# A change to a kernel

A Trainium2 kernel in raw Bass. Each change is traced through the code before it is run; then its result is given, and at the end why.

## The inputs

From the reference program:

~~~python
kernel_name = 'mk_seq_preln_d1_jaxref_r4_5c19c4'
~~~

The reference program's inputs, by name, type and shape:

~~~text
L0_attn_x: float32 [16, 512, 512]
L0_attn_Wq: float32 [256, 512]
L0_attn_Wk: float32 [256, 512]
L0_attn_Wv: float32 [512, 512]
L0_attn_Wog: float32 [512, 512]
L0_attn_Wig: float32 [8, 512]
L0_attn_big: float32 [8]
L0_attn_Wfg: float32 [8, 512]
L0_attn_bfg: float32 [8]
L0_attn_gamma: float32 [8, 64]
L0_attn_Wout: float32 [512, 512]
L0_ffn_w1: float32 [2048, 512]
L0_ffn_b1: float32 [2048]
L0_ffn_w2: float32 [512, 2048]
L0_ffn_b2: float32 [512]
~~~

## The kernel

This version passes the check below. Parts that the changes do not touch are left out, as marked.

~~~python
from contextlib import ExitStack
import concourse.bass as bass
from concourse import mybir
F32 = mybir.dt.float32
F16 = mybir.dt.float16
I32 = mybir.dt.int32
ALU = mybir.AluOpType
ACT = mybir.ActivationFunctionType
AX = mybir.AxisListType
RMAX = bass.bass_isa.ReduceOp.max
RADD = bass.bass_isa.ReduceOp.add
P = 128
# ... lines 13 to 16 left out
X_SCALE = 2.0 ** 11
# ... lines 18 to 20 left out
HI, LO = 0, 1
def at(b, per, k):
    return b * per + k
class Chain:
    def __init__(self, b, per):
        self.b, self.per, self.n = b, per, 0
    def next(self):
        self.n += 1
        assert self.n <= self.per, self.n
        return at(self.b, self.per, self.n)
DVE_L, DVE_A = 3, 6 + 4 + 4 * 5 + 4 + 2
POOL_A = 4
def block_program(nc, x, Wq, Wk, Wv, Wog, Wig, big, Wfg, bfg, gamma, Wout, w1, b1, w2, b2, out):
    B, S, D = x.shape
    QK, DV_ALL = Wq.shape[0], Wv.shape[0]
    NH, DHV = gamma.shape
    DQ = QK // NH
    FF = w1.shape[0]
    T = S // P
    KD = D // P
    NF = FF // P
# ... lines 42 to 44 left out
    GATE_F = 32
    GROWS = GATE_F + NH
    ROW_C, ROW_EM, ROW_G = range(3)
    STACK = 2 * 32 + NH
    UNITS = FF * D // (P * D)
    LATE = S - P
    G_V, G_QK, G_O, G_OUT = range(4)
    C_V, C_QK, C_O, C_OUT = (g * D for g in range(4))
    W_GATE, W_V, W_QK, W_O, W_OUT, W_GELU, GAMMA = range(7)
    EARLY, LATER = slice(W_GATE, W_QK), slice(W_QK, GAMMA)
    assert (T, KD, HG, QK, DV_ALL) == (4, 4, 2, 256, D)
# ... lines 56 to 62 stand in the diff
    U_T2 = -KD
    PF_USES = NF + T
    U_GT, U_U, U_H = 0, 1, T
# ... lines 66 to 68 left out
    with ExitStack() as ctx:
        def sb(name, shape, dt=F32):
            return ctx.enter_context(nc.sbuf_tensor(name, shape, dt))
        def pb(name):
            return ctx.enter_context(nc.psum_tensor(name, [P, 2, 512], F32))
        def sem(name):
            return ctx.enter_context(nc.semaphore(name))
        wT = sb("wT", [P, 2, KD, 4 * D], F16)
        wgT = sb("wgT", [P, KD, 2, P // 2], F16)
        w1T = sb("w1T", [P, KD, FF], F16)
        w2T = sb("w2T", [P, NF, D], F16)
        b1c = sb("b1c", [P, NF])
        b2r = sb("b2r", [P, D])
        gate_bias = sb("gate_bias", [GROWS, 1])
# ... lines 83 to 90 left out
        floor2 = sb("floor2", [P, 6])
        wscale = sb("wscale", [P, 6])
        winv = sb("winv", [P, 6])
# ... lines 94 to 101 stand in the diff
        xT = sb("xT", [P, 2, T, KD, P], F16)
        hoT = sb("hoT", [P, T, 2, KD, P], F16)
        x2T = sb("x2T", [P, 2, T, KD, P], F16)
# ... lines 105 to 109 left out
        sig = sb("sig", [P, T, D])
        dec = sb("dec", [P, NH, S])
# ... lines 112 to 114 left out
        gT = sb("gT", [P, 2, NF, S], F16)
        stack = sb("stack", [STACK, S])
        gtok = sb("gtok", [P, T, 3, NH])
# ... lines 118 to 123 stand in the diff
        cent = [kT[:, i, :] for i in range(2)]
        head_parts = [qT[:, i, :].bitcast(F16).rearrange("p (a d) -> p a d", a=2) for i in range(2)]
        square = ktok[:, 0:2, :]
# ... lines 127 to 129 left out
        def qst(b):
            return xres[:, :, :].bitcast(F16).rearrange("p t (a s) -> p (t a) s", s=S) if isinstance(b, int) and b == 0 \
                else gT[:, HI, NF - NH:NF, :]
        parts1, parts2 = (gT[:, LO, n * NF // 2:(n + 1) * NF // 2, :].rearrange("p (a t) d -> p a t d", a=2) for n in (1, 0))
        rows = gT[:, :, :, :].bitcast(F32).rearrange("p a n s -> p (a n s)").rearrange("p (n s) -> p n s", s=D)
        pa, pf, ps, ph = pb("pa"), pb("pf"), pb("ps"), pb("ph")
# ... lines 136 to 141 stand in the diff
        s_dchain = sem("s_dchain")
        s_sums = sem("s_sums")
        s_peak = sem("s_peak")
# ... lines 145 to 150 left out
        s_wfree = [sem(f"s_wfree{n}") for n in range(4)]
        s_abs = sem("s_abs")
        s_asum = sem("s_asum")
        s_allsum = sem("s_allsum")
        s_thr = sem("s_thr")
        s_low = [sem("s_low_pool"), sem("s_low_dve")]
        s_tern = sem("s_tern")
        s_ufill = sem("s_ufill")
        s_sign = sem("s_sign")
        s_low2, s_tern2 = sem("s_low2"), sem("s_tern2")
# ... lines 161 to 171 left out
        pf_free = [sem("pf_free0"), sem("pf_free1")]
# ... lines 173 to 216 left out
        PF_W1, PF_W2 = UNITS // 4, UNITS // 2
# ... lines 218 to 230 left out
        def by_tile(bank):
            return bank.rearrange("p (t c) -> p t c", c=P)
# ... lines 233 to 238 left out
        wbank = [ps[:, 0, :], ps[:, 1, :], pf[:, 0, :], pf[:, 1, :]]
        USES_V, USE_GATE, USES_QK, USES_O, USES_OUT = range(4), 4, range(5, 9), range(9, 13), range(13, 17)
        def group_rows(g):
# ... lines 242 to 249 stand in the diff
            return x2T[:, LO, u % 4, :, :].rearrange("p k c -> p (k c)")
        def pair_bank(q):
            return pf[:, q % 2, :].bitcast(F16).rearrange("p (u k c) -> p u k c", u=2, c=P)
        def load_w1(engine, n):
            engine.dma_start(rows[:, 4 * n:4 * n + 4, :],
                             w1.rearrange("(n p) d -> p n d", p=P)[:, 4 * n:4 * n + 4, :]).then_inc(s_w12[0][n], 16)
        block = ctx.enter_context(nc.Block())
        @block.sync
        def _(sp):
            sp.dma_start(xin[:, :, :], x[0].rearrange("(t p) d -> p t d", p=P)).then_inc(x_loaded, 16)
            for g, parts in enumerate(((Wv,), (Wq, Wk), (Wog,), (Wout,))):
                n = 0
                for w in parts:
                    k = w.shape[0] // P
                    sp.dma_start(group_rows(g)[:, n:n + k, :], w.rearrange("(n p) d -> p n d", p=P)).then_inc(s_wload[g], 16)
                    n += k
                if g == G_V:
                    sp.wait_ge(s_const, 1)
                    sp.dma_start(th[0:NH, :], Wig).then_inc(s_wload[4], 16)
                    sp.dma_start(th[GATE_F:GROWS, :], Wfg).then_inc(s_wload[4], 16)
                    sp.dma_start(gate_bias[0:NH, :], big.unsqueeze(1)).then_inc(s_bias, 16)
                    sp.dma_start(gate_bias[GATE_F:GROWS, :], bfg.unsqueeze(1)).then_inc(s_bias, 16)
            sp.dma_start(gcol[:, :], gamma.rearrange("h v -> (h v)").rearrange("(k p) -> p k", p=P),
                         allow_slow_non_contiguous=True).then_inc(s_small, 16)
            sp.dma_start(b1c[:, :], b1.rearrange("(n p) -> p n", p=P),
# ... lines 275 to 280 stand in the diff
                else:
                    sp.wait_ge(part2_ok, at(b - 1, 2, 2))
                sp.dma_start(xres[:, tiles, :], x[b].rearrange("(t p) d -> p t d", p=P)[:, tiles, :]
                             ).then_inc(res_last if tiles == RES_TILES[2] else res_loaded, 16)
            def gate_rows(b):
                sp.wait_ge(r_ok, at(b, 1, 1))
                sp.dma_start(gate_r[b], th[0:NH, :]).then_inc(r_stored, 16)
                sp.wait_ge(gate_act, at(b, 5, 4))
                sp.dma_start(gate_w[b], ge[:, 0:LATE]).then_inc(w_stored, 16)
                if not (isinstance(b, int) and b == 0):
                    sp.wait_ge(ph_fill, at(b, PH_USES, 0))
                sp.wait_ge(r_stored, at(b, 16, 16))
                for g in range(HG):
                    sp.dma_start(dec[:, g * H4:(g + 1) * H4, :],
                                 gate_r[b, g * H4:(g + 1) * H4, :].rearrange("h s -> (h s)").partition_broadcast(P)
                                 .rearrange("p (h s) -> p h s", s=S)).then_inc(r_loaded[g], 16)
                sp.wait_ge(w_stored, at(b, 16, 16))
# ... lines 298 to 301 left out
            def next_x(b):
                sp.dma_start(xin[:, :, :], x[b + 1].rearrange("(t p) d -> p t d", p=P)).then_inc(x_loaded, 16)
# ... lines 304 to 307 left out
            def transpose_x(b):
                sp.wait_ge(part1_ok, at(b, 1, -1))
                sp.wait_ge(pa_fill, pa_filled(b - 1, U_O + KD - 1))
# ... lines 311 to 313 left out
            def store(fb, t, wait=True):
                if wait:
                    result_ready(fb, t)
                sp.dma_start(out[fb, tok(t), :], x1b[:, t, :]).then_inc(out_stored[t], 16)
            def result_ready(fb, t):
                use = U_F2 + t
                sp.wait_ge(pf_free[use % 2], pf_done(fb, use))
            def heads_out(b, fb):
                for j in range(T):
                    if fb is not None and j < T - 1:
                        result_ready(fb, j)
                    sp.wait_ge(ho_lo[j], at(b, 1, 1))
# ... lines 326 to 334 left out
            sp.wait_ge(pa_fill, x_index(0, KD - 1) + 1)
            next_x(0)
            gate_rows(0)
            for n in range(4):
                sp.wait_ge(s_tern, 4 * (n + 1))
                sp.dma_start(rows[:, 4 * n:4 * n + 4, :],
                             w2.rearrange("(n p) (c d) -> p n c d", p=P, d=D)[:, n, :, :]).then_inc(s_w12[1][n], 16)
# ... lines 342 to 344 left out
            sp.wait_ge(pa_fill, x_index(1, KD - 1) + 1)
# ... lines 346 to 357 left out
            for t in range(T):
                sp.wait_ge(out_stored[t], 16 * B)
        @block.gpsimd
        def _(pool):
# ... lines 362 to 364 left out
            nc.gpsimd.memset(wgT[:, :, :, :], 0.0)
# ... lines 366 to 375 left out
            nc.gpsimd.affine_select(out=causal[:, :], in_=causal[:, :], compare_op=ALU.is_ge, fill=MASKED,
                                    base=0, pattern=[[1, P]], channel_multiplier=-1)
            nc.gpsimd.affine_select(out=own_head[:, :], in_=own_head[:, :], compare_op=ALU.is_ge, fill=0.0,
                                    base=0, pattern=[[-DQ, H4]], channel_multiplier=1).then_inc(s_pchain, 1)
            pool.wait_ge(s_pchain, 2)
# ... lines 381 to 389 stand in the diff
            def ternary_low():
                for u in range(0, UNITS, 2):
                    if u == 0:
# ... lines 393 to 399 stand in the diff
                        pool.wait_ge(r_loaded[n // 2], at(b, 16, 16))
                    rows_of = dec[:, 2 * n:2 * n + 2, :].rearrange("p h (t s) -> p (h t) s", s=P)
                    nc.gpsimd.tensor_tensor(rows_of, rows_of,
                                            causal[:, :].unsqueeze(1).to_broadcast([P, 2 * T, P]),
                                            ALU.add).then_inc(masked, 1)
# ... lines 405 to 415 left out
            def gated_lo(b, j):
                pool.wait_ge(ho_hi, at(b, T, j + 1))
                nc.gpsimd.tensor_tensor(head_parts[j % 2][:, LO, :], cent[j % 2], head_parts[j % 2][:, HI, :],
                                        ALU.subtract).then_inc(ho_lo[j], 1)
            def residual_bias(b, t):
# ... lines 421 to 424 left out
                nc.gpsimd.tensor_tensor(x1b[:, t, :], xres[:, t, :], b2r[:, :], ALU.add).then_inc(x1b_ok, 1)
# ... lines 426 to 429 left out
            def bounds(cols, sums, peaks, step):
# ... lines 431 to 435 left out
                nc.gpsimd.partition_all_reduce(bound[:, cols.start:last], peak[:, cols.start:last], P,
# ... lines 437 to 441 left out
            def sequence(b, ahead):
                if ahead:
                    layer_norm(b + 1)
# ... lines 445 to 456 stand in the diff
                gated_lo(b, T - 1)
                for t in range(T):
                    residual_bias(b, t)
# ... lines 460 to 465 left out
        def _(act):
            def sum_squares(g):
# ... lines 468 to 473 left out
                if g is None:
                    act.wait_ge(s_wload[4], 32)
                    nc.scalar.activation(sig[0:GROWS, 0, :], th, ACT.Square,
                                         accum_out=peak[0:GROWS, W_GATE:W_GATE + 1]).then_inc(s_sums, 1)
                else:
                    act.wait_ge(s_wload[g], 32 if g == G_QK else 16)
                    nc.scalar.activation(sig[:, :, :], group_rows(g), ACT.Square,
                                         accum_out=peak[:, W_V + g:W_V + g + 1]).then_inc(s_sums, 1)
            def weights_hi(*uses):
                for n in uses:
                    g, k = weight_use(n)
                    act.wait_ge(s_wfill, n + 1)
# ... lines 486 to 513 stand in the diff
                    nc.scalar.activation(w1T[:, :, 2 * q * P:(2 * q + 2) * P].rearrange("p k (u c) -> p u k c", c=P),
# ... lines 515 to 528 stand in the diff
                    for u in (2 * q, 2 * q + 1):
                        nc.scalar.activation(w2T[:, 4 * (u % 4):4 * (u % 4) + 4, tok(u // 4)],
                                             pf[:, u % 2, :].rearrange("p (k c) -> p k c", c=P),
                                             ACT.Sign).then_inc(pf_free[u % 2], 1)
            def split_hi(b, ks):
                for k in ks:
                    n = x_index(b, k)
                    act.wait_ge(pa_fill, n + 1)
                    nc.scalar.activation(xT[:, HI, :, k, :], by_tile(pa[:, n % 2, :]), ACT.Copy, scale=X_SCALE).then_inc(x_hi, 1)
            def tokens_hi(b):
                act.wait_ge(xn_ok, at(b, T, T))
                nc.scalar.activation(parts1[:, HI, :, :], xin[:, :, :], ACT.Copy, scale=X_SCALE).then_inc(part1_hi, 1)
            def tokens2_hi(fb, half):
                act.wait_ge(xn2_ok, at(fb, T, half.stop))
                nc.scalar.activation(parts2[:, HI, half, :], xres[:, half, :], ACT.Copy, scale=X_SCALE).then_inc(part2_hi, 1)
            def gates(b, fb):
                def between(*uses):
                    if isinstance(b, int) and b == 0:
                        weights_hi(*uses)
                act.wait_ge(pa_fill, pa_filled(b, U_GATE))
                nc.scalar.activation(th, pa[P // 2:P // 2 + GROWS, U_GATE % 2, :], ACT.Copy).then_inc(gate_lo, 1)
                act.wait_ge(pa_free[U_GATE % 2], pa_done(b, U_GATE))
                nc.scalar.activation(th, th, ACT.Tanh, bias=gate_bias[:, 0:1],
                                     scale=evac[0:GROWS, W_GATE:W_GATE + 1]).then_inc(tanh_ok, 1)
# ... lines 553 to 562 left out
                nc.scalar.activation(stack[32:32 + NH, :], gu, ACT.Exp, scale=-1.0).then_inc(gate_act, 1)
# ... lines 564 to 577 left out
            def output_gate(b, *ns):
                for n in ns:
                    use = U_O + n
                    act.wait_ge(pa_fill, pa_filled(b, use))
                    nc.scalar.activation(sig[:, n, :], pa[:, use % 2, :], ACT.Copy,
                                         scale=evac[:, W_O:W_O + 1]).then_inc(pa_free[use % 2], 1)
            def sigmoids(b):
                for n in (U_O + 2, U_O + 3):
                    act.wait_ge(pa_free[n % 2], pa_done(b, n))
                nc.scalar.activation(sig[:, :, :], sig[:, :, :], ACT.Sigmoid).then_inc(sig_ok, 1)
# ... lines 588 to 591 left out
            def keys(b, *ns):
                act.wait_ge(gate_act, at(b, 5, 5))
                for n in ns:
                    use = U_K + n
                    act.wait_ge(pa_fill, pa_filled(b, use))
                    nc.scalar.activation(kT[:, n, :], pa[:, use % 2, :], ACT.Copy,
                                         scale=evac[:, W_QK:W_QK + 1]).then_inc(pa_free[use % 2], 1)
            def queries(b, *ns):
# ... lines 600 to 602 left out
                for n in ns:
                    use = U_Q + n
                    act.wait_ge(pa_fill, pa_filled(b, use))
                    nc.scalar.activation(qT[:, n, :], pa[:, use % 2, :], ACT.Copy,
                                         scale=evac[:, W_GELU:W_GELU + 1]).then_inc(pa_free[use % 2], 1)
            def decay(b, first):
                act.wait_ge(masked, at(b, NH // 2, first // 2 + 1))
                if first == 0:
                    act.wait_ge(ph_free, at(b, PH_USES, U_GT + 1))
                for h in (first, first + 1):
                    for j in range(T):
                        last = nc.scalar.activation(dec[:, h, tok(j)], dec[:, h, tok(j)], ACT.Exp,
                                                    bias=gtok[:, j, ROW_C, h:h + 1])
                    last.then_inc(d_ok, 1)
            def split2_hi(fb, ks):
                for k in ks:
                    act.wait_ge(pf_fill, pf_filled(fb, U_T2 + k))
                    nc.scalar.activation(x2T[:, HI, :, k, :], by_tile(pf[:, (U_T2 + k) % 2, :]), ACT.Copy,
                                         scale=X_SCALE).then_inc(x2t_hi, 1)
            def gelu(fb, f):
# ... lines 623 to 628 left out
                nc.scalar.activation(g32[:, f % 2, :], pf[:, use % 2, :], ACT.Gelu, bias=b1c[:, f:f + 1],
                                     scale=1.0 / X_SCALE).then_inc(pf_free[use % 2], 1)
                act.wait_ge(pf_free[use % 2], pf_done(fb, use))
                nc.scalar.activation(gT[:, HI, f, :], g32[:, f % 2, :], ACT.Copy,
                                     scale=wscale[:, W_GELU:W_GELU + 1]).then_inc(g_hi, 1)
# ... lines 634 to 636 left out
            def gated_hi(b, j):
# ... lines 638 to 640 left out
                nc.scalar.activation(head_parts[j % 2][:, HI, :], cent[j % 2], ACT.Copy).then_inc(ho_hi, 1)
            def sequence(b, fb, ahead):
                gates(b, fb)
                run_f = fb is not None
                if run_f:
# ... lines 646 to 648 left out
                    if ahead:
                        tokens_hi(b + 1)
# ... lines 651 to 668 stand in the diff
                output_gate(b, 1)
                decay(b, 4)
                output_gate(b, 2)
                decay(b, 6)
                output_gate(b, 3)
                if run_f:
# ... lines 675 to 711 stand in the diff
            sum_squares(G_V)
            sum_squares(None)
            sum_squares(G_QK)
            split_hi(0, range(KD))
# ... lines 716 to 721 stand in the diff
            sequence(B - 1, B - 2, False)
            split2_hi(B - 1, range(KD))
# ... lines 724 to 727 left out
        def _(dve):
            ch_setup = Chain(0, 99)
            def setup_step(ins):
                ins.then_inc(s_dchain, 1)
                dve.wait_ge(s_dchain, ch_setup.next())
            def largest():
                dve.wait_ge(s_ident, 1)
                for g in (G_O, G_OUT):
                    dve.wait_ge(s_wload[g], 16)
                    nc.vector.tensor_reduce(peak[:, W_V + g:W_V + g + 1], group_rows(g), AX.XY, ALU.max,
# ... lines 738 to 773 left out
            def weights_lo(*uses):
                for n in uses:
                    g, k = weight_use(n)
# ... lines 777 to 816 stand in the diff
                nc.vector.tensor_tensor(dif[:, :], stats[:, :, 1], stats[:, :, 4], ALU.subtract)
                nc.vector.tensor_tensor(dev[:, :], stats[:, :, 2], stats[:, :, 5], ALU.add).then_inc(order, 1)
                dve.wait_ge(order, ch.next())
                nc.vector.tensor_scalar(mean[:, :], mean[:, :], 0.5, None, ALU.mult)
                nc.vector.scalar_tensor_tensor(dif[:, :], dif[:, :], 0.25, dif[:, :], ALU.mult, ALU.mult)
                nc.vector.tensor_scalar(dev[:, :], dev[:, :], 1.0 / D, LN_EPS, ALU.mult, ALU.add).then_inc(order, 1)
                dve.wait_ge(order, ch.next())
            def norm_stats(b):
# ... lines 825 to 829 left out
                dve.wait_ge(dve_l, ch.next())
                mean_var(dve_l, ch)
                nc.vector.tensor_tensor(ve[:, :], dif[:, :], dev[:, :], ALU.add).then_inc(var1, 1)
            def norm_apply(b):
                dve.wait_ge(rstd1_ok, at(b, 1, 1))
                for t in range(T):
                    nc.vector.tensor_scalar(xin[:, t, :], xin[:, t, :], mean[:, t:t + 1], rstd[:, t:t + 1],
                                            ALU.subtract, ALU.mult).then_inc(xn_ok, 1)
            def split_lo(b, ks):
                for k in ks:
                    n = x_index(b, k)
                    dve.wait_ge(x_hi, b * KD + k + 1)
                    nc.vector.scalar_tensor_tensor(xT[:, LO, :, k, :], by_tile(pa[:, n % 2, :]), X_SCALE, xT[:, HI, :, k, :],
                                                   ALU.mult, ALU.subtract).then_inc(pa_free[n % 2], 1)
            def tokens_lo(b):
                dve.wait_ge(part1_hi, at(b, 1, -1))
                nc.vector.scalar_tensor_tensor(parts1[:, LO, :, :], xin[:, :, :], X_SCALE, parts1[:, HI, :, :],
                                               ALU.mult, ALU.subtract).then_inc(part1_ok, 1)
            def tokens2_lo(fb, half, n):
                dve.wait_ge(part2_hi, at(fb, 2, n + 1))
                nc.vector.scalar_tensor_tensor(parts2[:, LO, half, :], xres[:, half, :], X_SCALE, parts2[:, HI, half, :],
                                               ALU.mult, ALU.subtract).then_inc(part2_ok, 1)
            def gate_decay(b, ch, between):
                dve.wait_ge(gate_lo, at(b, 1, 1))
                nc.vector.tensor_tensor(th, pa[0:GROWS, U_GATE % 2, :], th, ALU.add).then_inc(pa_free[U_GATE % 2], 1)
                dve.wait_ge(tanh_ok, at(b, 1, 1))
                nc.vector.tensor_scalar(ge, th[GATE_F:GROWS, :], CAP, None, ALU.mult).then_inc(dve_a, 1)
                dve.wait_ge(dve_a, ch.next())
# ... lines 858 to 979 left out
            def residual(b, t, ch):
# ... lines 981 to 991 left out
                if t == T - 1:
                    mean_var(dve_a, ch)
                    nc.vector.tensor_tensor(ve[:, :], dif[:, :], dev[:, :], ALU.add).then_inc(var2, 1)
            def norm2_apply(fb, tiles):
                dve.wait_ge(rstd2_ok, at(fb, 1, 1))
                for t in tiles:
                    dve.wait_ge(x1b_ok, at(fb, T, t + 1))
                    nc.vector.tensor_scalar(xres[:, t, :], xres[:, t, :], mean[:, t:t + 1], rstd[:, t:t + 1],
                                            ALU.subtract, ALU.mult).then_inc(xn2_ok, 1)
            def split2_lo(fb, ks):
                for k in ks:
                    use = U_T2 + k
                    dve.wait_ge(x2t_hi, k + 1)
                    nc.vector.scalar_tensor_tensor(x2T[:, LO, :, k, :], by_tile(pf[:, use % 2, :]), X_SCALE, x2T[:, HI, :, k, :],
                                                   ALU.mult, ALU.subtract).then_inc(pf_free[use % 2], 1)
            def gelu_lo(fb, f, after_parts=None):
# ... lines 1008 to 1010 left out
                nc.vector.scalar_tensor_tensor(gT[:, LO, f, :], g32[:, f % 2, :], wscale[:, W_GELU:W_GELU + 1],
                                               gT[:, HI, f, :], ALU.mult, ALU.subtract).then_inc(gs_ok, 1)
            def result(fb, t):
# ... lines 1014 to 1016 left out
                nc.vector.scalar_tensor_tensor(x1b[:, t, :], pf[:, use % 2, :], winv[:, W_GELU:W_GELU + 1], x1b[:, t, :],
                                               ALU.mult, ALU.add).then_inc(pf_free[use % 2], 1)
            def sequence(b, fb, ahead):
                ca = Chain(b, DVE_A)
                run_f = fb is not None
# ... lines 1022 to 1025 left out
                if run_f:
                    for n, half in enumerate(HALVES):
                        tokens2_lo(fb, half, n)
                else:
                    weights_lo(*USES_O[0:2])
                if ahead:
                    norm_apply(b + 1)
                if not run_f:
                    weights_lo(*USES_O[2:4])
                split_parts(b, ca, U_K, kT[:, :, :])
                for h in range(H4):
                    stack_heads(kst, (HI, HI, LO, LO), h, k_ok)
                    if h == 1:
                        keys_first(b)
# ... lines 1040 to 1046 stand in the diff
                dve.wait_ge(kq_ok, at(b, H4, H4))
                if run_f and ahead:
                    tokens_lo(b + 1)
                def hidden(*fs):
                    if run_f:
# ... lines 1052 to 1054 left out
                for n in range(NH):
                    if not run_f:
                        ternary(2 * n, 2 * n + 1)
                    weigh(b, n)
                    hidden(2 + n)
# ... lines 1060 to 1100 stand in the diff
                assert ca.n == DVE_A, ca.n
            norm_stats(0)
            norm_apply(0)
            bounds(EARLY, 1)
            split_lo(0, (0, 1))
            scales(EARLY, 1)
            split_lo(0, (2, 3))
            weights_lo(*USES_V)
            weights_lo(USE_GATE)
# ... lines 1110 to 1117 left out
            split2_lo(B - 1, range(KD))
# ... lines 1119 to 1122 left out
        @block.tensor
        def _(pe):
            PARTS = ((HI, HI), (HI, LO), (LO, HI))
# ... lines 1126 to 1132 stand in the diff
                        pe.wait_ge(s_wload[4], 32)
# ... lines 1134 to 1140 stand in the diff
                        else:
                            last = nc.tensor.transpose(bank[:, i * GROWS:(i + 1) * GROWS], th[:, tok(i)],
                                                       ident[0:GROWS, 0:GROWS])
# ... lines 1144 to 1150 stand in the diff
                    pe.wait_ge(pf_free[q % 2], q // 2)
                for i in range(2):
                    for k in range(KD):
                        last = nc.tensor.transpose(pair_bank(q)[:, i, k, :], tern(2 * q + i)[:, tok(k)], ident16[:, :])
                last.then_inc(s_ufill, 1)
            def ternary2_transpose(q):
                pe.wait_ge(s_sign, q + 1)
                pe.wait_ge(s_tern2, q + 1)
                for n in range(2):
                    pe.wait_ge(pf_free[n], PF_W1 + q)
                for k in range(KD):
                    nc.tensor.matmul(pf[:, 0, tok(k)], tern(2 * q)[:, tok(k)], ident16[:, :], start=True, stop=False)
                    nc.tensor.matmul(pf[:, 0, tok(k)], low(2 * q)[:, tok(k)], ident16[:, :], start=False, stop=True)
                    last = nc.tensor.matmul(pf[:, 1, tok(k)], tern(2 * q + 1)[:, tok(k)], ident16[:, :], start=True, stop=True)
                last.then_inc(s_ufill2, 1)
# ... lines 1166 to 1170 left out
            def take_pf(fb, use):
                pe.wait_ge(pf_free[use % 2], pf_taken(fb, use))
# ... lines 1173 to 1176 left out
            def transposes(b, ks):
                for k in ks:
                    n = x_index(b, k)
                    bank = pa[:, n % 2, :]
                    if n >= 2:
                        pe.wait_ge(pa_free[n % 2], n // 2)
                    for t in range(T):
                        if k == 0:
                            pe.wait_ge(xn_ok, at(b, T, t + 1))
                        last = nc.tensor.transpose(bank[:, tok(t)], xin[:, t, tok(k)], ident[:, :])
                    last.then_inc(pa_fill, 1)
# ... lines 1188 to 1193 left out
            def gates(b):
                bank = take_pa(b, U_GATE)
# ... lines 1196 to 1201 left out
            def features(b, use, col):
                bank = take_pa(b, use)
# ... lines 1204 to 1208 left out
            def tokens(b, use, src, col):
                bank = take_pa(b, use)
# ... lines 1211 to 1275 left out
            def project(b, t):
                pe.wait_ge(hoT_loaded[t], at(b, 16, 16))
                tokens(b, U_Y + t, hoT[:, t, :, :, :], C_OUT)
            def transposes2(fb, ks):
                for k in ks:
                    bank = take_pf(fb, U_T2 + k)
# ... lines 1282 to 1286 left out
            def up(fb, f):
                bank = take_pf(fb, U_F1 + f)
# ... lines 1289 to 1297 left out
            def down(fb, t, fs):
                bank = take_pf(fb, U_F2 + t) if fs[0] == 0 else pf[:, (U_F2 + t) % 2, :]
# ... lines 1300 to 1307 left out
            FIRST, SECOND, ALL = range(NF // 2), range(NF // 2, NF), range(NF)
            QUARTER = [range(NF // 4 * i, NF // 4 * (i + 1)) for i in range(4)]
            def sequence(b, fb, ahead):
# ... lines 1311 to 1314 left out
                def model(t, fs):
                    if fb is not None:
                        down(fb, t, fs)
                first = fb is None
                def prepare(*uses):
                    if first:
                        weights(*uses)
# ... lines 1322 to 1339 left out
                if first:
                    weights_ready(*USES_O)
# ... lines 1342 to 1348 left out
                for n in range(NH):
                    if n != 1:
                        scores(b, max(n, 1))
# ... lines 1352 to 1400 stand in the diff
                if ahead:
                    x_ready(b + 1)
            weights(*USES_V)
            transposes(0, range(KD))
            weights(USE_GATE)
# ... lines 1406 to 1410 left out
            transposes2(B - 1, range(KD))
# ... lines 1412 to 1431 left out
~~~

## The check

Each version is built for the chip and then run in the instruction-level simulator with its race detector on. The run must end, and the outputs must be finite and agree with the reference within bounds. A version can fail by a data race, a semaphore race, a deadlock, NaN or inf, wrong values, a read of memory that it has not written, or a refusal by the build. The simulator fills memory that was never written with NaN and refuses most reads of bytes that still belong to an earlier tile.

## Change 1, to the kernel above

~~~diff
--- before.py
+++ after.py
@@ -56,7 +56,7 @@
     HEADS = [g * H4 + h for h in range(H4) for g in range(HG)]
     U_GATE, U_V, U_K, U_Q, U_O, U_KLAST = 0, 1, 5, 7, 9, 13
     U_Y = 14
-    X_PAIRS = (U_Y + 1, U_Y + 2)
+    X_PAIRS = (U_Y, U_Y + 1)
     PA_USES = U_Y + T
     PS_USES = (1 + NH // 2, NH // 2)
     U_F1, U_F2 = 0, NF
@@ -94,8 +94,8 @@
         gcol = sb("gcol", [P, KD])
         split_scale = sb("split_scale", [P, 2])
         evac = sb("evac", [P, 6])
-        asum = sb("asum", [P, UNITS // 2])
-        thr = sb("thr", [P, 4])
+        asum1, asum2 = sb("asum1", [P, UNITS // 2]), sb("asum2", [P, KD])
+        w12 = sb("w12", [P, 4, 2])
         xin = sb("xin", [P, T, D])
         xres = sb("xres", [P, T, D])
         x1b = sb("x1b", [P, T, D])
@@ -118,6 +118,7 @@
         stats = sb("stats", [P, T, 6])
         mean, dif, dev, ve, rstd = (sb(n, [P, T]) for n in ("mean", "dif", "dev", "ve", "rstd"))
         den, hsum, hvar, hinv = (sb(n, [P, NH]) for n in ("den", "hsum", "hvar", "hinv"))
+        asums, totals, thr, nthr = (w12[:, i, :] for i in range(4))
         gu, gl = g32[0:NH, 0, :], g32[0:NH, 1, :]
         gi, gf = kT[0:NH, 0, :], kT[0:NH, 1, :]
         th, ge = qT[0:GROWS, 0, :], qT[0:NH, 1, :]
@@ -136,6 +137,7 @@
         s_wload = [sem(f"s_wload{g}") for g in range(5)]
         s_bias, s_small = sem("s_bias"), sem("s_small")
         s_w12 = [[sem(f"s_w{w}load{n}") for n in range(4)] for w in (1, 2)]
+        s_w2early = [sem(f"s_w2early{n}") for n in range(4)]
         s_const = sem("s_const")
         s_ident = sem("s_ident")
         s_pchain = sem("s_pchain")
@@ -242,8 +244,13 @@
             return x1b[:, :, :] if g == G_OUT else rows[:, 4 * g:4 * g + 4, :]
         def weight_use(n):
             return (None, None) if n == USE_GATE else divmod(n - (n > USE_GATE), KD)
-        def w_read(n):
-            return n // 4 + 1
+        def w_bank(n):
+            return n % 2 if n in USES_OUT else n % 4
+        def w_taken(n):
+            return sum(w_bank(m) == w_bank(n) for m in range(n))
+        def early_w2(n):
+            return (dec[:, 0:T, :], dec[:, T:2 * T, :], xres[:, :, :],
+                    x2T[:, :, :, :, :].bitcast(F32).rearrange("p a t k c -> p (a t k c)").rearrange("p (t d) -> p t d", d=D))[n]
         def tern(u):
             return x2T[:, HI, u % 4, :, :].rearrange("p k c -> p (k c)")
         def low(u):
@@ -275,6 +282,8 @@
                          allow_slow_non_contiguous=True).then_inc(s_small, 16)
             sp.dma_start(b2r[:, :], b2.partition_broadcast(P)).then_inc(s_small, 16)
             load_w1(sp, G_OUT)
+            for n in range(4):
+                sp.dma_start(early_w2(n), w2.rearrange("(n p) (c d) -> p n c d", p=P, d=D)[:, n, :, :]).then_inc(s_w2early[n], 16)
             def residual(b, tiles):
                 if isinstance(b, int) and b == 0:
                     sp.wait_ge(ps_fill, sum(PS_USES))
@@ -381,9 +390,9 @@
             nc.gpsimd.affine_select(out=own_head[:, :], in_=own_head[:, :], compare_op=ALU.is_ge, fill=0.0,
                                     base=DQ - 1, pattern=[[DQ, H4]], channel_multiplier=-1)
             nc.gpsimd.tensor_copy(ident16[:, :], ident[:, :]).then_inc(s_ident, 1)
-            def w_sum(n):
-                pool.wait_ge(s_asum, n + 1)
-                nc.gpsimd.partition_all_reduce(thr[:, 1:2], thr[:, 0:1], P, RADD).then_inc(s_allsum, 1)
+            def w_sums():
+                pool.wait_ge(s_asum, 1)
+                nc.gpsimd.partition_all_reduce(totals, asums, P, RADD).then_inc(s_allsum, 1)
             def layer_norm(b):
                 pool.wait_ge(var1, at(b, 1, 1))
                 nc.gpsimd.tensor_tensor(rstd[:, :], ve[:, :], half[:, 0:T], ALU.pow).then_inc(rstd1_ok, 1)
@@ -393,7 +402,7 @@
                         pool.wait_ge(s_thr, 1)
                     if u >= 4:
                         pool.wait_ge(s_tern, u - 3)
-                    nc.gpsimd.tensor_scalar(low(u), rows[:, u, :], thr[:, 3:4], None, ALU.is_le).then_inc(s_low[0], 1)
+                    nc.gpsimd.tensor_scalar(low(u), rows[:, u, :], nthr[:, 0:1], None, ALU.is_le).then_inc(s_low[0], 1)
             def decay(b):
                 for n in range(NH // 2):
                     if n % 2 == 0:
@@ -445,12 +454,10 @@
                 first = isinstance(b, int) and b == 0
                 decay(b)
                 if first:
-                    w_sum(0)
+                    w_sums()
                     ternary_low()
                 weigh_queries(b)
                 head_norm(b, 0)
-                if first:
-                    w_sum(1)
                 for j in range(1, T):
                     gated_lo(b, j - 1)
                     head_norm(b, j)
@@ -486,28 +493,29 @@
                     if n in (USES_V[0], USES_QK[0]):
                         act.wait_ge(s_scales, 1 if n == USES_V[0] else 2)
                     if g is None:
-                        nc.scalar.activation(wgT[:, :, HI, 0:GROWS], wbank[n % 4][:, 0:KD * GROWS].rearrange("p (k r) -> p k r", r=GROWS),
+                        nc.scalar.activation(wgT[:, :, HI, 0:GROWS], wbank[w_bank(n)][:, 0:KD * GROWS].rearrange("p (k r) -> p k r", r=GROWS),
                                              ACT.Copy, scale=wscale[:, W_GATE:W_GATE + 1]).then_inc(s_whi, 1)
                     else:
                         scale = gcol[:, k:k + 1] if g == G_OUT else wscale[:, W_V + g:W_V + g + 1]
-                        nc.scalar.activation(wT[:, HI, k, g * D:(g + 1) * D], wbank[n % 4], ACT.Copy,
+                        nc.scalar.activation(wT[:, HI, k, g * D:(g + 1) * D], wbank[w_bank(n)], ACT.Copy,
                                              scale=scale).then_inc(s_whi, 1)
             def replace_rows(g):
                 act.wait_ge(s_wfill, (USES_V, USES_QK, USES_O)[g][-1] + 1)
                 if g == G_O:
                     act.wait_ge(s_peak, 1)
                 load_w1(act, g)
-            def absolute_sums(w, done, *ns):
+            def absolute_sums2():
+                for n in range(4):
+                    act.wait_ge(s_w2early[n], 16)
+                    nc.scalar.activation(early_w2(n), early_w2(n), ACT.Abs, accum_out=asum2[:, n:n + 1]).then_inc(s_abs, 1)
+            def absolute_sums1(done, *ns):
                 for i, n in enumerate(ns):
-                    act.wait_ge(s_w12[w][n // 2], 16)
-                    if done + i > 0:
-                        act.wait_ge(s_abs, done + i)
-                    else:
+                    act.wait_ge(s_w12[0][n // 2], 16)
+                    act.wait_ge(s_abs, 4 + done + i)
+                    if done + i == 0:
                         act.wait_ge(gate_act, 5)
-                    if w == 1 and n == 0:
-                        act.wait_ge(s_asum, 1)
                     nc.scalar.activation(g32[:, :, :], rows[:, 2 * n:2 * n + 2, :], ACT.Abs,
-                                         accum_out=asum[:, n:n + 1]).then_inc(s_abs, 1)
+                                         accum_out=asum1[:, n:n + 1]).then_inc(s_abs, 1)
             def ternary_out(*pairs):
                 for q in pairs:
                     act.wait_ge(s_ufill, q + 1)
@@ -515,14 +523,13 @@
                                          pair_bank(q), ACT.Copy).then_inc(pf_free[q % 2], 1)
             def signs(*pairs):
                 for q in pairs:
-                    if q == 0:
-                        act.wait_ge(s_thr, 2)
+                    act.wait_ge(s_w12[1][q // 2], 16)
                     if q < 2:
                         act.wait_ge(s_ufill, UNITS // 2)
                     else:
                         act.wait_ge(s_ufill2, q - 1)
-                    nc.scalar.activation(tern(2 * q), rows[:, 2 * q, :], ACT.Sign, bias=thr[:, 3:4])
-                    nc.scalar.activation(low(2 * q), rows[:, 2 * q, :], ACT.Sign, bias=thr[:, 2:3]).then_inc(s_sign, 1)
+                    nc.scalar.activation(tern(2 * q), rows[:, 2 * q, :], ACT.Sign, bias=nthr[:, 1:2])
+                    nc.scalar.activation(low(2 * q), rows[:, 2 * q, :], ACT.Sign, bias=thr[:, 1:2]).then_inc(s_sign, 1)
             def ternary2_out(*pairs):
                 for q in pairs:
                     act.wait_ge(s_ufill2, q + 1)
@@ -651,18 +658,18 @@
                     queries(b, 1)
                 else:
                     weights_hi(*USES_O[0:2])
-                    absolute_sums(0, 0, 6)
+                    absolute_sums1(0, 6)
                     keys(b, 0)
                     replace_rows(G_QK)
                     weights_hi(*USES_O[2:4])
                     keys(b, 1)
                     replace_rows(G_O)
                     gate_columns(b)
-                    absolute_sums(0, 1, 7, 0)
+                    absolute_sums1(1, 7, 0)
                     queries(b, 0)
-                    absolute_sums(0, 3, 1)
+                    absolute_sums1(3, 1)
                     queries(b, 1)
-                    absolute_sums(0, 4, 2, 3, 4, 5)
+                    absolute_sums1(4, 2, 3, 4, 5)
                 decay(b, 0)
                 output_gate(b, 0)
                 decay(b, 2)
@@ -675,37 +682,35 @@
                     for f in range(NF):
                         gelu(fb, f)
                 else:
-                    ternary_out(*range(0, 5))
-                    for n in range(3):
-                        absolute_sums(1, UNITS // 2 + n, n)
-                        ternary_out(5 + n)
-                    absolute_sums(1, UNITS // 2 + 3, 3, 4, 5)
-                    weights_hi(*USES_OUT)
-                    absolute_sums(1, UNITS // 2 + 6, 6, 7)
-                def between(make, use=()):
+                    ternary_out(0)
+                    sigmoids(b)
+                    ternary_out(*range(1, 8))
+                def between(make=(), use=(), out=()):
                     if not run_f:
+                        ternary2_out(*use)
                         signs(*make)
-                        ternary2_out(*use)
+                        weights_hi(*out)
+                between((0, 1))
+                between((2,), (0,))
+                between((), (1,))
                 squares(b, 0)
-                sigmoids(b)
+                if run_f:
+                    sigmoids(b)
+                between(out=USES_OUT[0:2])
+                between((3,), (2,))
                 squares(b, 1)
                 gated_hi(b, 0)
-                between((0,))
-                between((1,))
+                between(out=USES_OUT[2:4])
+                between((4,), (3,))
                 squares(b, 2)
-                between((), (0,))
-                between((2,))
                 gated_hi(b, 1)
-                between((), (1,))
+                between((5,), (4,))
                 squares(b, 3)
-                between((3,), (2,))
                 gated_hi(b, 2)
-                between((4,), (3,))
                 if not run_f:
                     split_hi(b + 1, (0, 1))
-                between((5,), (4,))
+                between((6,), (5,))
                 gated_hi(b, 3)
-                between((6,), (5,))
                 if not run_f:
                     split_hi(b + 1, (2, 3))
                 between((7,), (6, 7))
@@ -716,6 +721,7 @@
             weights_hi(*USES_V)
             weights_hi(USE_GATE)
             replace_rows(G_V)
+            absolute_sums2()
             sequence(0, None, True)
             with act.Fori(1, B - 1) as b:
                 sequence(b, b - 1, True)
@@ -777,40 +783,43 @@
                     dve.wait_ge(s_whi, n + 1)
                     if g is None:
                         hi, lo = (wgT[:, :, part, 0:GROWS] for part in (HI, LO))
-                        src = wbank[n % 4][:, 0:KD * GROWS].rearrange("p (k r) -> p k r", r=GROWS)
+                        src = wbank[w_bank(n)][:, 0:KD * GROWS].rearrange("p (k r) -> p k r", r=GROWS)
                         scale = wscale[:, W_GATE:W_GATE + 1]
                     else:
                         hi, lo = (wT[:, part, k, g * D:(g + 1) * D] for part in (HI, LO))
-                        src = wbank[n % 4]
+                        src = wbank[w_bank(n)]
                         scale = gcol[:, k:k + 1] if g == G_OUT else wscale[:, W_V + g:W_V + g + 1]
-                    nc.vector.scalar_tensor_tensor(lo, src, scale, hi, ALU.mult, ALU.subtract).then_inc(s_wfree[n % 4], 1)
-            def threshold(w):
-                dve.wait_ge(s_abs, UNITS // 2 * (w + 1))
-                nc.vector.tensor_reduce(thr[:, 0:1], asum[:, :], AX.X, ALU.add).then_inc(s_asum, 1)
-                dve.wait_ge(s_allsum, w + 1)
-                nc.vector.tensor_scalar(thr[:, 2:3], thr[:, 1:2], 1.0 / (FF * D), 0.7, ALU.mult, ALU.mult).then_inc(s_dchain, 1)
-                dve.wait_ge(s_dchain, ch_setup.next())
-                nc.vector.tensor_scalar(thr[:, 3:4], thr[:, 2:3], -1.0, None, ALU.mult).then_inc(s_thr, 1)
-                dve.wait_ge(s_thr, w + 1)
+                    nc.vector.scalar_tensor_tensor(lo, src, scale, hi, ALU.mult, ALU.subtract).then_inc(s_wfree[w_bank(n)], 1)
+            def thresholds():
+                dve.wait_ge(s_abs, 4 + UNITS // 2)
+                nc.vector.tensor_reduce(asums[:, 0:1], asum1[:, :], AX.X, ALU.add)
+                nc.vector.tensor_reduce(asums[:, 1:2], asum2[:, :], AX.X, ALU.add).then_inc(s_asum, 1)
+                dve.wait_ge(s_allsum, 1)
+                setup_step(nc.vector.tensor_scalar(thr, totals, 1.0 / (FF * D), 0.7, ALU.mult, ALU.mult))
+                nc.vector.tensor_scalar(nthr, thr, -1.0, None, ALU.mult).then_inc(s_thr, 1)
+                dve.wait_ge(s_thr, 1)
             def ternary(*units):
                 for u in units:
                     by_pool = u % 2 == 0
                     if not by_pool:
                         if u >= 4:
                             dve.wait_ge(s_tern, u - 3)
-                        nc.vector.tensor_scalar(low(u), rows[:, u, :], thr[:, 3:4], None, ALU.is_le).then_inc(s_low[1], 1)
+                        nc.vector.tensor_scalar(low(u), rows[:, u, :], nthr[:, 0:1], None, ALU.is_le).then_inc(s_low[1], 1)
                     dve.wait_ge(s_low[u % 2], u // 2 + 1)
                     if u >= 4:
                         dve.wait_ge(s_ufill, u // 2 - 1)
-                    nc.vector.scalar_tensor_tensor(tern(u), rows[:, u, :], thr[:, 2:3], low(u), ALU.is_ge,
+                    nc.vector.scalar_tensor_tensor(tern(u), rows[:, u, :], thr[:, 0:1], low(u), ALU.is_ge,
                                                    ALU.subtract).then_inc(s_tern, 1)
             def ternary2(q):
                 u = 2 * q + 1
+                dve.wait_ge(s_w12[1][q // 2], 16)
                 if q >= 2:
                     dve.wait_ge(s_ufill2, q - 1)
-                nc.vector.tensor_scalar(low(u), rows[:, u, :], thr[:, 3:4], None, ALU.is_le).then_inc(s_low2, 1)
+                else:
+                    dve.wait_ge(s_ufill, UNITS // 2)
+                nc.vector.tensor_scalar(low(u), rows[:, u, :], nthr[:, 1:2], None, ALU.is_le).then_inc(s_low2, 1)
                 dve.wait_ge(s_low2, q + 1)
-                nc.vector.scalar_tensor_tensor(tern(u), rows[:, u, :], thr[:, 2:3], low(u), ALU.is_ge,
+                nc.vector.scalar_tensor_tensor(tern(u), rows[:, u, :], thr[:, 1:2], low(u), ALU.is_ge,
                                                ALU.subtract).then_inc(s_tern2, 1)
             def mean_var(order, ch):
                 nc.vector.tensor_tensor(mean[:, :], stats[:, :, 1], stats[:, :, 4], ALU.add)
@@ -1040,7 +1049,7 @@
                         chunk_decay(b)
                 dve.wait_ge(k_ok, at(b, H4, H4))
                 if not run_f:
-                    threshold(0)
+                    thresholds()
                 split_parts(b, ca, U_Q, qT[:, :, :])
                 for h in range(H4):
                     stack_heads(qst(b), (HI, LO, HI, LO), h, kq_ok)
@@ -1060,41 +1069,39 @@
                     if n == 3:
                         keys_last(b)
                         state(b, 0)
+                def between(q, *uses):
+                    if not run_f:
+                        ternary2(q)
+                        weights_lo(*uses)
+                between(0)
                 state(b, 1)
                 hidden(10, 11, 12)
+                between(1)
                 state(b, 2)
                 hidden(13, 14, 15)
                 def done(t):
                     if run_f:
                         result(fb, t)
-                def between(q):
-                    if not run_f:
-                        ternary2(q)
                 done(0)
                 head_stats(b, 0, ca)
-                if not run_f:
-                    weights_lo(*USES_OUT)
-                    threshold(1)
+                between(2, *USES_OUT[0:2])
                 head_stats(b, 1, ca)
-                between(0)
-                between(1)
                 done(1)
+                between(3, *USES_OUT[2:4])
                 head_stats(b, 2, ca)
-                between(2)
-                between(3)
+                between(4)
                 head_stats(b, 3, ca)
                 done(2)
-                between(4)
+                between(5)
+                if not run_f:
+                    split_lo(b + 1, (0, 1))
                 gated(b, 3)
-                between(5)
+                between(6)
                 residual(b, 0, ca)
                 if not run_f:
-                    split_lo(b + 1, (0, 1))
-                between(6)
+                    split_lo(b + 1, (2, 3))
                 between(7)
                 residual(b, 1, ca)
-                if not run_f:
-                    split_lo(b + 1, (2, 3))
                 residual(b, 2, ca)
                 done(3)
                 residual(b, 3, ca)
@@ -1126,7 +1133,7 @@
             def weights(*uses):
                 for n in uses:
                     g, k = weight_use(n)
-                    bank = wbank[n % 4]
+                    bank = wbank[w_bank(n)]
                     if n == 0:
                         pe.wait_ge(s_ident, 1)
                     if g is None:
@@ -1134,7 +1141,7 @@
                     elif k == 0:
                         pe.wait_ge(s_wload[g], 32 if g == G_QK else 16)
                     if n >= 4:
-                        pe.wait_ge(s_wfree[n % 4], n // 4)
+                        pe.wait_ge(s_wfree[w_bank(n)], w_taken(n))
                     for i in range(4):
                         if g is not None:
                             last = nc.tensor.transpose(bank[:, tok(i)], group_rows(g)[:, i, tok(k)], ident[:, :])
@@ -1144,7 +1151,7 @@
                     last.then_inc(s_wfill, 1)
             def weights_ready(*uses):
                 for n in uses:
-                    pe.wait_ge(s_wfree[n % 4], w_read(n))
+                    pe.wait_ge(s_wfree[w_bank(n)], w_taken(n) + 1)
             def ternary_transpose(q):
                 pe.wait_ge(s_tern, 2 * q + 2)
                 if q >= 2:
@@ -1352,49 +1359,40 @@
                     if first:
                         ternary_transpose(n)
                     hidden(2 + n)
+                def between(q, *uses):
+                    if first:
+                        ternary2_transpose(q)
+                        weights(*uses)
                 outer(b, 1)
                 hidden(10, 11, 12)
+                between(0)
                 outer(b, 2)
                 hidden(13, 14, 15)
-                def between(q):
-                    if first:
-                        ternary2_transpose(q)
+                between(1)
                 model(0, ALL)
                 chunk(b, 0)
-                if first:
-                    for n in range(2):
-                        pe.wait_ge(pf_free[n], PF_W1)
-                    weights(*USES_OUT)
+                prepare(*USES_OUT[0:2])
                 model(1, FIRST)
                 chunk(b, 1)
                 model(1, SECOND)
-                if first:
-                    weights_ready(*USES_OUT)
+                between(2, *USES_OUT[2:4])
                 chunk(b, 2)
-                between(0)
                 model(2, FIRST)
-                between(1)
+                between(3)
                 chunk(b, 3)
-                between(2)
                 model(2, SECOND)
-                between(3)
-                project(b, 0)
                 between(4)
                 if first:
-                    transposes(b + 1, (0,))
-                model(3, QUARTER[0])
+                    transposes(b + 1, (0, 1))
+                    weights_ready(*USES_OUT)
+                project(b, 0)
+                model(3, FIRST)
+                between(5)
                 if first:
-                    transposes(b + 1, (1,))
-                model(3, QUARTER[1])
-                between(5)
+                    transposes(b + 1, (2, 3))
                 project(b, 1)
-                if first:
-                    transposes(b + 1, (2,))
+                model(3, SECOND)
                 between(6)
-                model(3, QUARTER[2])
-                if first:
-                    transposes(b + 1, (3,))
-                model(3, QUARTER[3])
                 project(b, 2)
                 between(7)
                 project(b, 3)
~~~

### Trace

1. The hunks, in order.
- X_PAIRS moves from (15, 16) to (14, 15); it concerns `pa` use indices.
- `asum`/`thr` become `asum1` [P,8], `asum2` [P,4] and `w12` [P,4,2]; `asums, totals, thr, nthr` are its four [P,2] rows.
- Four new semaphores `s_w2early`.
- `w_read` is replaced by `w_bank`/`w_taken`; USES_OUT (13..16) now uses only wbank 0/1, the `ps` banks. `early_w2(n)` views `dec`, `xres` and `x2T`.
- SP loads w2 early into those views.
- Pool: one `w_sums` replaces two `w_sum` calls; `ternary_low` reads `nthr[:, 0:1]`.
- ACT: `absolute_sums2`, `absolute_sums1`, `signs` and `between` get new bodies, and the calls are rescheduled.
- DVE: `thresholds`, a new wait in `ternary2`, calls rescheduled.
- PE: bank and count functions, calls rescheduled, the `pf_free` waits before `weights(*USES_OUT)` removed.

2. Shapes of the early loads. P = 128 and FF = 2048 give UNITS = NF = 16, and w2 viewed as `p n c d` at one n is [128, 4, 512]. `dec[:, 0:T, :]`, `dec[:, T:2 * T, :]` and `xres` are [128, 4, 512] F32. `x2T` has 2·4·4·128 F16 = 8192 bytes per partition, which is 2048 F32 = 4·512. The shapes agree.

3. Does anything overwrite these views before the sums are taken? ACT waits `s_w2early[n], 16`, takes Abs in place and raises `s_abs`. The first `dec` load by SP waits `gate_act, at(b, 5, 4)`; ACT issues the gate instructions after `absolute_sums2()`, and the Trainium skill's ScalarE queue is strict FIFO. The DVE writes of `qst(0)` in `xres` follow `thresholds()`, which waits `s_abs, 4 + UNITS // 2`. Pool and DVE writes of `tern`/`low` in `x2T` follow `s_thr`. Earlier uses in omitted lines cannot be judged; the printed ones are ordered.

4. `s_abs` counting. `absolute_sums2` gives 4. `absolute_sums1` runs (0; 6), (1; 7, 0), (3; 1), (4; 2, 3, 4, 5), waiting for 4, 5, 6, 7, 8, 9, 10, 11 in turn, and ends at 12 = 4 + 8. Each wait equals the number of earlier increments. `asum1` columns 0..7 and `asum2` columns 0..3 are all written before the reduces. This closes.

5. Threshold chain. Two `tensor_reduce` fill both `asums` columns, the second raising `s_asum`; Pool waits 1 and writes `totals`; DVE waits `s_allsum, 1`, runs `setup_step` on `thr`, then `nthr`, then waits `s_thr, 1`. Column 0 serves w1, column 1 w2. `signs` no longer waits `s_thr`, but its wait on `s_w12[1][q // 2]` follows an SP load gated by `s_tern, 4 * (n + 1)`, which DVE raises only after `s_thr`. Ordered.

6. Weight bank counts. Uses 0..12 give bank 0: 0, 4, 8, 12; bank 1: 1, 5, 9. Use 13 is in bank 1 and waits 3; 14 in bank 0 waits 4; 15 in bank 1 waits 4, meaning 13 was read; 16 in bank 0 waits 5. `weights_ready` waits one more than each. The counts match `s_wfree[w_bank(n)]` increments. Whether the last `ps` scores are read before use 13 is open here, since the lines that read them are left out. The old code also put 13 and 16 in `ps` after `chunk(b, 0)`, but this point cannot be settled from print.

7. `pf` counts. `ternary_out` gives each bank 4 = PF_W1. `ternary2_transpose(q)` waits 4 + q on both banks; `ternary2_out(q)` adds 1 to each. For q = 0: 4, met. For q = 7: 11, met after `ternary2_out(6)`. Consistent.

8. ACT order in `between`. The new body is `ternary2_out(*use)`, then `signs(*make)`, then `weights_hi(*out)`. The old body ran `signs` first. First trips: `between((0, 1))` raises `s_sign` to 2; `between((2,), (0,))` waits `s_ufill2, 1`, which PE gives from `s_sign >= 1` and `s_tern2 >= 1`; `signs(2)` then also needs `s_ufill2, 1`. Fine. Middle: `between((4,), (3,))` waits `s_ufill2 >= 4`; PE's `ternary2_transpose(3)` needs `s_sign >= 4`, already raised by `signs(3)`. Fine.

9. Last trip. After `between((6,), (5,))`, `signs` has run for q = 0..6, so `s_sign` = 7. The unchanged line `between((7,), (6, 7))` then expands to `ternary2_out(6)`, `ternary2_out(7)`, `signs(7)`. Is there a source for the fill that `ternary2_out(7)` needs? It executes `act.wait_ge(s_ufill2, q + 1)`, that is 8. The eighth `s_ufill2` increment comes from PE's `ternary2_transpose(7)`, which starts with `pe.wait_ge(s_sign, q + 1)`, that is 8. The eighth `s_sign` increment belongs to `signs(7)`, behind the blocked wait on the same ACT queue. The printed definitions have no other producer of `s_sign`, and the listed `make` arguments name 7 only there.

10. Can the cycle be avoided by a schedule? ACT waits on PE and PE waits on ACT, in program order on both. `ternary2_out(6)` passes, since `s_sign` = 7 lets `ternary2_transpose(6)` run; then ACT stands at 8 with `s_ufill2` = 7. PE stands before `project(b, 3)`. No timing changes this.

11. Other moves, briefly. X_PAIRS (14, 15) fits PE's `transposes(b + 1, (0, 1))` before `project(b, 0)` and (2, 3) before `project(b, 1)`. `ternary2` for q < 2 gained `s_ufill, UNITS // 2`, so the `x2T` slots are free of w1 pairs. For q >= 2 slot reuse waits `s_ufill2, q - 1`, the count after pair q - 2.

12. Ranking. The loads, sums, banks and counts close as far as printed, apart from the omitted `ps` reads. The circular wait between ACT at `s_ufill2 >= 8` and PE at `s_sign >= 8` in block 0 is certain on every schedule. The run is forecast to stop there, before the loop over later blocks.

Verdict before the run: it deadlocks (chance of passing: 3 in 100).

### Result

The version deadlocked.

~~~text
DeadlockException: Deadlock detected!
simulate(): machine quiescent with 9 timeline(s) still parked — deadlock:
  Core 0: PE waits for ACT, ACT waits for PE.
  The program has branches, so an instruction said to be still to come may never run.
  Core 0: PE is stuck at I-3519 (EventSemaphore, just before kernel.py:1169): s_sign (Sem143) is 7 and must be >= 8. ACT I-821 (Activation, kernel.py:532) would add 1, but comes 4 instructions after I-816, where ACT is stuck.
  Core 0: ACT is stuck at I-816 (Activation, kernel.py:537): s_ufill2 (Sem146) is 7 and must be >= 8. PE I-3532 (Matmult, kernel.py:1171) would add 1, but comes 13 instructions after I-3519, where PE is stuck.
  Core 0: DVE is stuck at I-1915 (EventSemaphore, just before kernel.py:996): pa_fill (Sem165) is 25 and must be >= 26. PE I-3546 (Matmult, kernel.py:1220) would add 1, but comes 26 instructions after I-3519, where PE is stuck; 36 more instructions would add to it.
  Core 0: PL is stuck at I-410 (TensorTensor, kernel.py:434): pa_free1 (Sem170) is 12 and must be >= 13. ACT I-848 (Activation, kernel.py:583) would add 1, but comes 15 instructions after I-816, where ACT is stuck; 18 more instructions would add to it.
  Core 0: SP is stuck at I-5251 (FusedRegOps, just before kernel.py:296): r_ok (Sem195) is 1 and must be >= 2. DVE I-1995 (TensorTensor, kernel.py:887) wo
~~~

## Trying a fix

Step 9 found this: ACT I-816, in `ternary2_out(7)`, needs `s_ufill2` 8, while PE I-3519 needs `s_sign` 8, raised only by ACT I-821 in `signs(7)`. The repair must put `signs(7)` between `ternary2_out(6)` and `ternary2_out(7)`; no other printed `between` call does this.

~~~diff
--- before.py
+++ after.py
@@ -714,5 +714,6 @@
                 if not run_f:
                     split_hi(b + 1, (2, 3))
-                between((7,), (6, 7))
+                between((7,), (6,))
+                between((), (7,))
             sum_squares(G_V)
             sum_squares(None)
~~~

ACT now drains pair 6, raising both `pf_free` counts to 11, then runs `signs(7)`, whose `s_ufill2 >= 6` already holds. PE can fill pair 7 once `s_tern2` is 8, and ACT then drains it, ending at `pf_free` 12. No count changes. The remaining risk is a fault in the later blocks, which the stalled run never reached: a left-out wait on `pa`, `pf` or `x2T` may not fit the new order. Chance of passing: 85 in 100.

The patched version passed the check.

The run confirms that the split call cures the fault; it adds no wait, and pair 6 is still drained before `signs(7)`. The try's claim that `signs(7)` must stand between the two drains is too strict: it must come before `ternary2_out(7)`, but it may also come before `ternary2_out(6)`, as in the code before the change, since it needs only `s_ufill2 >= 6`. The patched version was not run on a chip. The forecast's "later blocks, which the stalled run never reached" is false for SP: its `r_ok` wait of 2 is `at(b, 1, 1)` with b = 1, in `gate_rows`. The check shows no other fault.

## Why change 1 failed

The deciding rule comes from the code: an in-order stream must not wait for the effect of its own later instruction. The Trainium skill's PSUM page, which calls the ScalarE queue strict FIFO, supports it, so a chip would be expected to hang as well (not run). Before the change the same call was safe because the body of `between` ran `signs` first, and `signs(7)` needed only the fill of pair 5.

The trace in hindsight. The forecast was right, and by the reported cause; steps 9 and 10 decided it. Step 12's "before the loop over later blocks" holds for ACT and PE, while SP had already gone on to block 1. Step 1 is short, since it speaks of one new wait in `ternary2` where the diff adds two, on `s_w12[1][q // 2]` and on `s_ufill`, and nothing rests on that. Step 6 left open whether the last `ps` reads precede use 13; the patched version keeps those lines, so the simulator finds no fault there, though nothing is shown for a chip. The same holds for the uses of `dec`, `xres` and `x2T` before the early loads in step 3. Step 11's fit of `X_PAIRS` rested on `x_index`, whose body is left out.

To carry over. When the order of a helper's steps is swapped, re-expand every call, the last included, and check whether a wait now stands ahead of an increment on the same queue that its release needs, directly or through another engine.
